# A change to a kernel

A Trainium2 kernel in Tile. Each change is traced through the code before it is run; then its result is given, and at the end why.

## The inputs

The reference program's inputs, by name, type and shape:

~~~text
x: float32 [32, 112, 256]
ctx_1024: float32 [32, 375, 256]
L0_attn_W_qkv: float32 [256, 768]
L0_attn_W_out: float32 [256, 256]
L0_xattn_Wq: float32 [256, 256]
L0_xattn_Wkv: float32 [256, 512]
L0_xattn_Wo: float32 [256, 256]
L0_xattn_rel_bias: float32 [32, 16]
L0_ffn_router_w: float32 [8, 256]
L0_ffn_gate_w: float32 [8, 256, 512]
L0_ffn_gate_b: float32 [8, 512]
L0_ffn_up_w: float32 [8, 256, 512]
L0_ffn_up_b: float32 [8, 512]
L0_ffn_down_w: float32 [8, 512, 256]
L0_ffn_down_b: float32 [8, 256]
~~~

## The kernel

This version passes the check below. Parts that the changes do not touch are left out, as marked.

~~~python
from contextlib import ExitStack
from functools import partial
import numpy as np
import concourse.bass as bass
import concourse.tile as tile
from concourse import mybir
from concourse.masks import make_identity
from concourse._compat import with_exitstack
F32 = mybir.dt.float32
I32 = mybir.dt.int32
AF = mybir.ActivationFunctionType
ALU = mybir.AluOpType
AX = mybir.AxisListType
PSUM = bass.MemoryType.PSUM
DRAM = bass.MemoryType.DRAM
B, S, D = 32, 112, 256
H, DH = 16, 16
K = 375
WINDOW = 64
NBUCKET = 32
E, FF = 8, 512
P = 128
GB = 4
NG = B // GB
GT = GB * S
KC = 125
NKC = K // KC
NC2 = D // P
NFC = FF // P
NREL = S + K - 1
MASKED = -1.0e30
FAR = 3.0e38
EPS = 1e-5
NX = 5
NWARM = 24
LAG = 4
CAP = B * S
EARLY = 6
NFIRST = 10
NPAIR = 14
NHALF = 15
NTAIL = 3
NT = NPAIR + NHALF
NB = 2 * NPAIR + NHALF
TOK = B * S
ROW = D + 1 + E
NONE = E * CAP
IN_ORDER = {mybir.EngineType.PE, mybir.EngineType.DVE, mybir.EngineType.Activation}
FILLS = 28
WROW = NC2 * FF * 2 + NFC * D + 2 * NFC
def _bucket(rel):
    n = abs(rel)
    starts = (12, 16, 23, 32, 46, 64, 91)
    b = n if n < 8 else 8 + sum(n >= s for s in starts)
    return b + (16 if rel > 0 else 0)
def _one_hot_buckets():
    t = np.zeros((NBUCKET, NREL), np.float32)
    for j in range(NREL):
        t[_bucket(K - 1 - j), j] = 1.0
    return t
def _head_parity():
    odd = (np.arange(P) // DH) % 2
    return np.stack([1 - odd, odd], 1).astype(np.float32)
@with_exitstack
def decoder_kernel(
    ctx: ExitStack,
    tc: tile.TileContext,
    x: bass.AP,
    ctx_t: bass.AP,
    w_qkv: bass.AP,
    w_out: bass.AP,
    wq: bass.AP,
    wkv: bass.AP,
    wo: bass.AP,
    rel_bias: bass.AP,
    router_t: bass.AP,
    expert_w: bass.AP,
    down_b: bass.AP,
    one_hot: bass.AP,
    parity: bass.AP,
    out: bass.AP,
):
    nc = tc.nc
    const = ctx.enter_context(tc.tile_pool(name="const", bufs=1))
    resid = ctx.enter_context(tc.tile_pool(name="resid", bufs=1))
    slots = ctx.enter_context(tc.tile_pool(name="slots", bufs=1, space=DRAM))
    xs = {}
    taken = resid.tile([P, E], F32, name="taken")
    xslots = slots.tile([NONE + 1, ROW], F32, name="xslots")
    def load_x(g):
        xs[g] = resid.tile([S, GB, D], F32, tag="x", name=f"x{g}", bufs=NX)
        nc.sync.dma_start(xs[g], x[g * GB:(g + 1) * GB].rearrange("b s d -> s b d"))
    load_x(0)
    ident = const.tile([P, P], F32, name="ident")
    make_identity(nc, ident)
    par = const.tile([P, 2], F32, name="par")
    nc.sync.dma_start(par, parity)
    loose = {}
    def pool_order():
        traced = nc.cur_bb.bb.instructions
        mark, before_these, these, group = traced[-1], [], [], None
        def queue():
            nonlocal mark, before_these, these, group
            k = len(traced)
            while traced[k - 1] is not mark:
                k -= 1
            mark = traced[-1]
            for ins in traced[k:]:
                if ins.engine != mybir.EngineType.Pool:
                    continue
                own = loose.get(ins.name)
                if own is None or own != group:
                    before_these, these, group = these or before_these, [], own
                these.append(ins)
                for other in before_these:
                    tc.add_manual_dep(
                        ins, other.name,
                        mybir.DependencyInfo(
                            mybir.DependencyClass.NoSync, mybir.DependencyReason.DATA
                        ),
                        reason="order",
                    )
        return queue
    keep = ctx.enter_context(tc.tile_pool(name="keep", bufs=1))
    small = ctx.enter_context(tc.tile_pool(name="small", bufs=3))
    dram = ctx.enter_context(tc.tile_pool(name="dram", bufs=1, space=DRAM))
    ps_sc = ctx.enter_context(tc.tile_pool(name="ps_sc", bufs=4, space=PSUM))
    ps_tr = ctx.enter_context(tc.tile_pool(name="ps_tr", bufs=2, space=PSUM))
    ps_pj = ctx.enter_context(tc.tile_pool(name="ps_pj", bufs=2, space=PSUM))
    def whole(name, shape, pattern, base=0, channel=0):
        i = keep.tile(shape, I32, tag="whole", name=f"{name}_i")
        nc.gpsimd.iota(i, pattern=pattern, base=base, channel_multiplier=channel)
        f = keep.tile(shape, F32, name=name)
        nc.gpsimd.tensor_copy(f, i)
        return f
    def over(v, shape, axis):
        return v.unsqueeze(axis).to_broadcast(shape)
    def row_of(ap):
        return bass.IndirectOffsetOnAxis(ap=ap, axis=0)
    with ExitStack() as att, ExitStack() as own_att:
        wpool = att.enter_context(tc.tile_pool(name="wpool", bufs=1))
        one = att.enter_context(tc.tile_pool(name="one", bufs=1))
        two = att.enter_context(tc.tile_pool(name="two", bufs=2))
        selfp = own_att.enter_context(tc.tile_pool(name="selfp", bufs=1, side="right"))
        def weight(name, ap, n, pool=wpool):
            t = pool.tile([P, NC2, n], F32, tag=name, name=name)
            nc.sync.dma_start(t, ap.rearrange("(c p) n -> p c n", p=P))
            return t
        w_qkv_sb = weight("w_qkv_sb", w_qkv, 3 * D, selfp)
        w_out_sb = weight("w_out_sb", w_out, D, selfp)
        hot = two.tile([NBUCKET, NREL], F32, tag="ct", name="hot")
        nc.sync.dma_start(hot, one_hot)
        rb = wpool.tile([NBUCKET, H], F32, name="rb")
        nc.sync.dma_start(rb, rel_bias)
        wq_sb = weight("wq_sb", wq, D, selfp)
        wkv_sb = weight("wkv_sb", wkv, 2 * D)
        wo_sb = weight("wo_sb", wo, D)
        rw_sb = keep.tile([P, NC2, 32], F32, name="rw_sb")
        db_sb = keep.tile([64, D], F32, name="db_sb")
        gates_sb = keep.tile([S, 2, 2, 32], F32, name="gates_sb")
# ... lines 161 to 167 left out
        neghalf = keep.tile([S, GB], F32, name="neghalf")
        nc.gpsimd.memset(neghalf, -0.5)
        normed = {}
        def first_norm():
            xg = xs[0]
            st = small.tile([S, GB, nc.vector.BN_STATS_DIM], F32, tag="st", name="st_first")
            mv = small.tile([S, GB, nc.vector.BN_AGGR_DIM], F32, tag="mv", name="mv_first")
            rstd = small.tile([S, GB], F32, tag="rstd", name="rstd_first")
            shift = small.tile([S, GB], F32, tag="shift", name="shift_first")
            xn = selfp.tile([S, GB, D], F32, tag="xn", name="xn_first")
# ... lines 178 to 201 left out
        warm = ps_pj.tile([P, P], F32, tag="pj", name="warm")
# ... lines 203 to 205 left out
        wmask = selfp.tile([S, S], F32, name="wmask")
# ... lines 207 to 215 left out
        before = keep.tile([S, E, E], F32, name="before")
# ... lines 217 to 221 left out
        earlier = keep.tile([S, S], F32, name="earlier")
# ... lines 223 to 227 left out
        ones = keep.tile([S, P], F32, name="ones")
# ... lines 229 to 231 left out
        zeros = wpool.tile([P, ROW], F32, name="zeros")
# ... lines 233 to 237 left out
        bias = wpool.tile([S, H, K], F32, name="bias")
        def spread_bias():
            vps = ps_pj.tile([P, 512], F32, tag="pj", name="vps")
            nc.tensor.matmul(vps[:H, :NREL], rb, hot, start=True, stop=True)
            by_rel = two.tile([H, NREL], F32, tag="ct", name="by_rel")
            nc.vector.tensor_copy(by_rel, vps[:H, :NREL])
            by_rel_d = dram.tile([H, NREL], F32, name="by_rel_d")
# ... lines 245 to 253 left out
        def follow(ins, others, reason):
            for other in others:
                tc.add_manual_dep(
                    ins, other.name,
                    mybir.DependencyInfo(mybir.DependencyClass.Sync, mybir.DependencyReason.DATA),
                    reason=reason,
                )
        def padded(name, rows, n, pool=wpool):
            t = pool.tile([rows, n, H, 2 * DH], F32, name=name)
            nc.gpsimd.memset(t, 0.0)
            nc.gpsimd.memset(t[:, :, :, DH:DH + 1], 1.0)
            return t
        v_self = padded("v_self", S, GB, selfp)
        outs = [one.tile([P, 2, 2, NC2, P], F32, name=f"outs{i}") for i in range(2)]
# ... lines 268 to 271 left out
        def norm(g, n, b2):
            xg = xs[g]
            if b2 == 0:
                normed[g, n] = (
                    small.tile([S, GB, nc.vector.BN_STATS_DIM], F32, tag="st", name=f"st{g}_{n}"),
                    small.tile([S, GB, nc.vector.BN_AGGR_DIM], F32, tag="mv", name=f"mv{g}_{n}"),
# ... lines 278 to 284 left out
            rstd = small.tile([S, GB], F32, tag="rstd", name=f"rstd{g}_{n}")
            shift = small.tile([S, GB], F32, tag="shift", name=f"shift{g}_{n}")
# ... lines 287 to 291 left out
        def scale(g, n, b2):
            if b2 == 0:
                tag, width = ("xr", ROW) if n == 3 else ("xn", D)
                pool = keep if n == 3 else selfp
                xn = pool.tile(
# ... lines 297 to 307 left out
        def norm_t(g, n, c):
            if c == 0:
                normed[g, n].append(keep.tile([P, NC2, GT], F32, tag="xnT", name=f"xnT{g}_{n}"))
            xn, xnT = normed[g, n]
            tp = ps_pj.tile([P, GB, S], F32, tag="pj", name=f"tp{g}_{n}_{c}")
            for b in range(GB):
                nc.tensor.transpose(tp[:, b, :], xn[:, b, c * P:(c + 1) * P], ident[:S, :S])
            nc.scalar.copy(xnT[:, c, :], tp.rearrange("p b s -> p (b s)"))
        def project(ps, w, xT):
            for k in range(NC2):
                nc.tensor.matmul(ps, w[:, k, :], xT[:, k, :], start=(k == 0), stop=(k == NC2 - 1))
        def by_parity(dst, ps, at_once=False):
            nc.scalar.mul(dst[:, 0, :], ps, par[:, 0:1])
            if at_once:
                nc.vector.tensor_scalar(dst[:, 1, :], ps, par[:, 1:2], None, op0=ALU.mult)
            else:
                nc.scalar.mul(dst[:, 1, :], ps, par[:, 1:2])
        def self_q(g, c):
            q = selfp.tile([P, GT], F32, tag=f"q_self{c}", name=f"q_self{g}_{c}")
            ps = ps_pj.tile([P, GT], F32, tag="pj", name=f"qps{g}_{c}")
            project(ps, w_qkv_sb[:, :, c * P:(c + 1) * P], normed[g, 1][1])
            nc.scalar.mul(q, ps, DH ** -0.5)
            self_in[g, c] = [q]
        def self_k(g, c):
            k = selfp.tile([P, 2, GT], F32, tag=f"k_self{c}", name=f"k_self{g}_{c}")
            ps = ps_pj.tile([P, GT], F32, tag="pj", name=f"kps{g}_{c}")
            project(ps, w_qkv_sb[:, :, D + c * P:D + (c + 1) * P], normed[g, 1][1])
            by_parity(k, ps, g == 0)
            self_in[g, c].append(k)
        def heads(v):
            return v.rearrange("q (h d) -> q h d", d=DH)
        def self_v(g, b2):
            xnT = normed[g, 1][1]
            ps = ps_pj.tile([S, 2, D], F32, tag="pj", name=f"vps{g}_{b2}")
# ... lines 342 to 352 left out
        def cross_queries(g, c):
            cross_q[g, c] = one.tile([P, 2, GT], F32, tag=f"q_cross{c}", name=f"q_cross{g}_{c}")
            ps = ps_pj.tile([P, GT], F32, tag="pj", name=f"q2ps{g}_{c}")
            project(ps, wq_sb[:, :, c * P:(c + 1) * P], normed[g, 2][1])
            by_parity(cross_q[g, c], ps, g == 0)
        def load_context(g, b):
            ct = two.tile([P, NC2, K], F32, tag="ct", name=f"ct{g}_{b}")
            nc.sync.dma_start(ct, ctx_t[g * GB + b].rearrange("(c p) k -> p c k", p=P))
            keys[g, b] = [ct]
        def cross_k(g, b, c):
            if c == 0:
                keys[g, b].append(two.tile([P, NC2, K], F32, tag="kT", name=f"kT{g}_{b}"))
            ct, kT = keys[g, b]
            ps = ps_pj.tile([P, K], F32, tag="pj", name=f"k2ps{g}_{b}_{c}")
            project(ps, wkv_sb[:, :, c * P:(c + 1) * P], ct)
            nc.scalar.copy(kT[:, c, :], ps)
        def cross_v(g, b, js):
            ct = keys[g, b][0]
            ps = ps_pj.tile([KC, len(js), D], F32, tag="pj", name=f"v2ps{g}_{b}_{js[0]}")
# ... lines 372 to 381 left out
        def scores(cross, selfs):
            name = "_".join(str(v) for part in (cross or (), *selfs) for v in part)
            w = two.tile([S, 4, K + S], F32, tag="w", name=f"w{name}", bufs=3)
            low = small.tile([S, 3, 4], F32, tag="low", name=f"low{name}")
            at = K if cross else 0
            sc = [ps_sc.tile([S, 512], F32, tag="sc", name=f"sc{name}_{r}") for r in range(4)]
# ... lines 388 to 397 left out
            if selfs:
                g, b, s = selfs[0]
                c, p = divmod(s, 2)
                n, at_b = len(selfs), slice(b * S, (b + 1) * S)
                q, k = self_in[g, c]
                for r in range(4):
# ... lines 404 to 409 left out
            if cross:
                spans.append((0, K))
            spans += [(at + i * S, at + (i + 1) * S) for i in range(len(selfs))]
            for r in range(4):
                for i, (lo, hi) in enumerate(spans):
                    if cross and i == 0:
                        c, p = divmod(cross[2], 2)
                        add = bias[:, 8 * c + 2 * r + p, :]
# ... lines 418 to 430 left out
        def weigh(cross, selfs, j, w):
            n = NKC if cross else 0
            if j == 0:
                name = "_".join(str(v) for part in (cross or (), *selfs) for v in part)
                wT = two.tile([KC, NKC + 1, 4, S], F32, tag="wT", name=f"wT{name}", bufs=3)
# ... lines 436 to 442 left out
            tp = ps_tr.tile([KC, 4, S], F32, tag="tr", name=f"{kind}tr{wT.name}_{j}")
# ... lines 444 to 446 left out
        def average(half, cross, own):
            sides = [("c", cross)] * bool(cross) + [("s", own)] * bool(own)
            av = ps_pj.tile(
                [P, len(sides), 2, S], F32, tag="pj",
                name="av" + "_".join(f"{k}{g}_{b}_{half}" for k, (g, b) in sides),
            )
            if half == 0:
                avs[cross, own] = outs.pop(0)
                outs.append(avs[cross, own])
            for i, (k, (g, b)) in enumerate(sides):
                for p in range(2):
                    wT, first = turned.pop((k, g, b, 2 * half + p))
                    n = NKC if k == "c" else 1
                    for j in range(n):
                        for r in range(4):
# ... lines 462 to 469 left out
                            )
            nc.scalar.copy(avs[cross, own][:, :len(sides), :, half, :S], av)
        queries = {}
        def divide(cross, own):
            out_t, n = avs[cross, own], bool(cross) + bool(own)
            by_q = one.tile([P, 2, 2, 8, 2 * DH], F32, tag="by_q", name=f"by_q{len(queries)}")
# ... lines 476 to 480 left out
            tot = small.tile([P, 32], F32, tag="tot_av", name=f"tot_av{len(queries)}")
# ... lines 482 to 487 left out
        def turn(cross, own):
            out_t, by_q, n = avs[cross, own], queries[cross, own], bool(cross) + bool(own)
            for i in range(n):
                nc.vector.transpose(
                    out_t[:, i, 0].rearrange("q c k -> q (c k)"),
                    by_q[:, i, :, :, 0:DH].rearrange("q p m d -> q m p d"),
                )
        def attended(cross, own):
# ... lines 496 to 498 left out
            ps = ps_pj.tile([S, len(sides), D], F32, tag="pj", name=f"ops{name}")
# ... lines 500 to 510 left out
        def logits(g):
            xnT = normed[g, 3][1]
            ps = ps_pj.tile([P, S], F32, tag="pj", name=f"lgps{g}")
            for k in range(NC2):
                for b in range(GB):
                    nc.tensor.matmul(
                        ps[32 * b:32 * b + 32, :], rw_sb[:, k, :], xnT[:, k, b * S:(b + 1) * S],
                        start=(k == 0), stop=(k == NC2 - 1),
                    )
            lT = small.tile([P, S], F32, tag="lT", name=f"lT{g}", bufs=1)
            nc.scalar.copy(lT, ps)
            probs[g] = lT
        def choose(g):
            ps = ps_pj.tile([S, GB, 32], F32, tag="pj", name=f"lg{g}")
            nc.tensor.transpose(ps.rearrange("s b e -> s (b e)"), probs[g], ident)
            lg = ps[:, :, :E]
            top = small.tile([S, GB], F32, tag="top", name=f"top{g}")
            pr = small.tile([S, GB, E], F32, tag="pr", name=f"pr{g}")
            nc.vector.tensor_reduce(top, lg, AX.X, ALU.max)
            nc.vector.tensor_tensor(
                pr, lg, top.unsqueeze(2).to_broadcast([S, GB, E]), op=ALU.subtract
            )
            nc.scalar.activation(pr, pr, AF.Exp)
            probs[g] = [pr]
        def share(g):
            pr = probs[g][0]
            tot = small.tile([S, GB], F32, tag="tot", name=f"tot{g}")
            nc.vector.tensor_reduce(tot, pr, AX.X, ALU.add)
            nc.vector.reciprocal(tot, tot)
            nc.gpsimd.tensor_tensor(
                pr, pr, tot.unsqueeze(2).to_broadcast([S, GB, E]), op=ALU.mult
            )
        def compare(g):
            pr = probs[g][0]
            mine = pr.unsqueeze(3).to_broadcast(four)
            other = pr.unsqueeze(2).to_broadcast(four)
            gt = small.tile(four, F32, tag="gt", name=f"gt{g}", bufs=1)
            eq = small.tile(four, F32, tag="eq", name=f"eq{g}", bufs=1)
            nc.vector.tensor_tensor(gt, other, mine, op=ALU.is_gt)
            nc.vector.tensor_tensor(eq, other, mine, op=ALU.is_equal)
            probs[g] += [gt, eq]
        def rank(g):
            share(g)
            compare(g)
        def front(g):
            pr, gt, eq = probs[g]
            nc.gpsimd.tensor_tensor(
                eq, eq, before.unsqueeze(1).to_broadcast(four), op=ALU.mult
            )
            nc.gpsimd.tensor_tensor(gt, gt, eq, op=ALU.add)
        def gate(g):
            pr, gt, _ = probs.pop(g)
            rank = small.tile([S, GB, E], F32, tag="rank", name=f"rank{g}", bufs=1)
            nc.vector.tensor_reduce(rank, gt, AX.X, ALU.add)
            picks = small.tile([S, 2, GB, E], F32, tag="picks", name=f"picks{g}", bufs=1)
            nc.gpsimd.tensor_scalar(picks[:, 0], rank, 0.5, None, op0=ALU.is_lt)
            nc.gpsimd.tensor_scalar(picks[:, 1], rank, 1.5, None, op0=ALU.is_lt)
            nc.gpsimd.tensor_tensor(pr, pr, picks[:, 1], op=ALU.mult)
            picked[g] = picks
            gates_of[g] = pr
        def total(g):
            pr = gates_of[g]
            tot2 = small.tile([S, GB], F32, tag="tot", name=f"tot2{g}")
            nc.vector.tensor_reduce(tot2, pr, AX.X, ALU.add)
            nc.gpsimd.tensor_scalar(tot2, tot2, 1e-9, None, op0=ALU.add)
            gates_of[g] = pr, tot2
# ... lines 577 to 589 left out
        def weight_gates(g):
            total(g)
            spread_gates(g)
        rows_of = {}
        def count(g):
            count = ps_pj.tile([P, 2, GB * E], F32, tag="pj", name=f"count{g}")
# ... lines 596 to 598 left out
            row = small.tile([S, GB, E], F32, tag="row", name=f"row{g}")
# ... lines 600 to 606 left out
        def address_parts(g):
            row, picks = rows_of[g], picked.pop(g)
            part = small.tile([S, 2, GB, E], F32, tag="part", name=f"part{g}", bufs=1)
            at = small.tile([S, 2, GB], F32, tag="at", name=f"at{g}")
            for k in range(2):
                nc.gpsimd.tensor_tensor(part[:, k], row, picks[:, k], op=ALU.mult)
            nc.gpsimd.tensor_tensor(part[:, 1], part[:, 1], part[:, 0], op=ALU.subtract)
            rows_of[g] = at, part
        def whole_address(g):
            at, part = rows_of[g]
            nc.vector.tensor_reduce(at, part, AX.X, ALU.add)
            to = small.tile([S, 2, GB], I32, tag="to", name=f"to{g}")
            nc.vector.tensor_copy(to, at)
            rows_of[g] = to
        def address(g):
            address_parts(g)
            whole_address(g)
        def send(g, b, ks=(0, 1)):
            to, xn = rows_of[g], normed[g, 3][0]
            for k in ks:
                sent = nc.gpsimd.indirect_dma_start(
                    out=xslots, out_offset=bass.IndirectOffsetOnAxis(
                        ap=to[:, k, b:b + 1], axis=0),
                    in_=xn[:, b, :], in_offset=None,
                )
                tc.declare_no_dep(sent.ins, group="sent", reason="rows differ")
                tc.add_to_no_dep_group("sent", sent.ins)
                all_sent.append(sent.ins)
                loose[sent.ins.name] = "sent"
        def blank(i, after):
            n = NONE // FILLS
            part = xslots[i * n:(i + 1) * n, :].rearrange("(p n) d -> p n d", p=P)
            filled = nc.sync.dma_start(part, zeros.unsqueeze(1).to_broadcast([P, n // P, ROW]))
            follow(filled.ins, [scored[after]], "not sooner")
        turned_gates = {}
        def turn_gates(g):
            tp = ps_pj.tile([64, 2, S], F32, tag="pj", name=f"gtp{g}")
            for i in range(2):
                nc.tensor.transpose(
                    tp[:, i, :], gates_sb[:, i].rearrange("s b e -> s (b e)"), ident[:S, :S]
                )
            gT = small.tile([64, 2, S], F32, tag="gT", name=f"gT{g}", bufs=1)
            nc.scalar.copy(gT, tp)
            turned_gates[g] = gT
        def down_bias(g):
            gT = turned_gates.pop(g)
            ps = [ps_pj.tile([S, 2, D], F32, tag="pj", name=f"dbps{g}_{b2}") for b2 in range(2)]
# ... lines 654 to 659 left out
            for b2 in range(2):
                half = xs[g][:, 2 * b2:2 * b2 + 2, :]
                nc.vector.tensor_tensor(half, half, ps[b2], op=ALU.add)
            mine = out[g * GT:(g + 1) * GT, :].rearrange("(b s) d -> s b d", s=S)
            nc.sync.dma_start(mine, xs[g])
        pairs, singles = slice(0, 2 * NPAIR), slice(2 * NPAIR, NB)
        edges = whole("edges", [P, E, CAP // P], [[0, E], [P, CAP // P]])
        evens = whole("evens", [P, E, CAP // P // 2], [[0, E], [2, CAP // P // 2]], base=2)
        region = whole("region", [P, E], [[CAP, E]])
        lane = whole("lane", [P, 1], [[0, 1]], channel=1)
        index = [whole("index_p", [P, NPAIR], [[1, NPAIR]])]
        index.append(whole("index_h", [P, NHALF], [[1, NHALF]]))
        slot_at = keep.tile([P, NB], F32, name="slot_at")
        beyond = keep.tile([P, NB], F32, name="beyond")
        for at_blocks, n, m in ((pairs, NPAIR, 2), (singles, NHALF, 1)):
            for t, step, base in ((slot_at, m * P, 0), (beyond, 0, TOK)):
                i = keep.tile([P, n, m], I32, tag="whole", name=f"of{m}_{base}_i")
# ... lines 677 to 682 left out
        upto = keep.tile([P, E, E], F32, name="upto")
# ... lines 684 to 689 left out
        in_tail = keep.tile([1, 1], I32, name="in_tail")
        def tmp(name, shape, tag=None, **kw):
            return keep.tile(shape, F32, tag=tag or name, name=f"{name}{len(plans)}", **kw)
        def marks(v, edges_, op, name):
            n = edges_.shape[-1]
            fills = tmp(f"fills_{name}", [P, E, n], "large")
            out_ = tmp(name, [P, E], bufs=2)
            nc.vector.tensor_tensor(fills, over(v, [P, E, n], 2), edges_, op=op)
            nc.vector.tensor_reduce(out_, fills, AX.X, ALU.add)
            return out_
        def lay_out(which, npair, nhalf, start, have, pairs_of, blocks_of):
            kinds = [(0, npair, slice(0, npair), 2)]
            if nhalf:
                kinds.append((1, nhalf, slice(npair, npair + nhalf), 1))
            nt = npair + nhalf
            ends, begins = tmp("ends", [P, 2, E]), tmp("begins", [P, 2, E])
            paired, left = tmp("paired", [P, E], bufs=2), tmp("left", [P, E])
            def in_order(k, counts):
                sums = tmp("sums", [P, E, E])
                nc.vector.tensor_tensor(sums, over(counts, [P, E, E], 1), upto, op=ALU.mult)
                nc.vector.tensor_reduce(ends[:, k], sums, AX.X, ALU.add)
                nc.vector.tensor_tensor(begins[:, k], ends[:, k], counts, op=ALU.subtract)
            in_order(0, pairs_of)
            nc.vector.tensor_scalar(ends[:, 0], ends[:, 0], float(npair), None, op0=ALU.min)
            nc.vector.tensor_scalar(begins[:, 0], begins[:, 0], float(npair), None, op0=ALU.min)
            nc.vector.tensor_tensor(paired, ends[:, 0], begins[:, 0], op=ALU.subtract)
            behind = tmp("behind", [P, 2, E])
            nc.vector.tensor_scalar(behind[:, 0], begins[:, 0], float(2 * P), None, op0=ALU.mult)
            yield
            if nhalf:
                nc.vector.scalar_tensor_tensor(
                    left, paired, -2.0, blocks_of, op0=ALU.mult, op1=ALU.add
                )
                in_order(1, left)
                nc.vector.tensor_scalar(
                    in_tail, ends[0:1, 1, E - 1:E], float(NTAIL - NHALF), 0.0,
                    op0=ALU.add, op1=ALU.max,
                )
                nc.vector.tensor_tensor(behind[:, 1], begins[:, 1], paired, op=ALU.subtract)
                nc.vector.tensor_tensor(behind[:, 1], behind[:, 1], paired, op=ALU.subtract)
                nc.vector.tensor_scalar(
                    behind[:, 1], behind[:, 1], float(P), None, op0=ALU.mult
                )
                yield
            own, past = tmp("own", [P, nt, E], bufs=2), tmp("past", [P, nt, E], "large")
            values = {"shift": tmp("shift_by", [P, 2, E]), "rest": tmp("rest_by", [P, 2, E])}
            for k, n, tiles_at, m in kinds:
                by = [P, n, E]
                i = over(index[k][:, :n], by, 2)
                nc.vector.tensor_tensor(
                    past[:, tiles_at], i, over(ends[:, k], by, 1), op=ALU.is_ge
                )
                nc.vector.tensor_tensor(
                    own[:, tiles_at], i, over(begins[:, k], by, 1), op=ALU.is_ge
                )
                nc.vector.tensor_tensor(
                    values["shift"][:, k], start, behind[:, k], op=ALU.subtract
                )
                nc.vector.tensor_tensor(values["rest"][:, k], have, behind[:, k], op=ALU.add)
            nc.vector.tensor_tensor(own, own, past, op=ALU.subtract)
            yield
            expert = tmp("expert", [P, nt])
            nc.vector.tensor_reduce(expert, past, AX.X, ALU.add)
            weigh_i = keep.tile([P, nt], I32, tag="weigh", name=f"weigh{which}", bufs=2)
            nc.vector.tensor_scalar(
                expert, expert, float(E - 1), float(P), op0=ALU.min, op1=ALU.mult
            )
            nc.vector.tensor_scalar(weigh_i, expert, lane[:, 0:1], None, op0=ALU.add)
            of_tile = {}
            for name in ("shift", "rest"):
                part = tmp(f"part_of_{name}", [P, nt, E], "large")
                for k, n, tiles_at, m in kinds:
                    nc.vector.tensor_tensor(
                        part[:, tiles_at], own[:, tiles_at],
                        over(values[name][:, k], [P, n, E], 1), op=ALU.mult,
                    )
                of_tile[name] = tmp(f"{name}_of", [P, nt])
                nc.vector.tensor_reduce(of_tile[name], part, AX.X, ALU.add)
            yield
            nb = 2 * npair + nhalf
            there, rows = tmp("there", [P, nb]), tmp("rows", [P, nb])
            for out_, op, v in ((there, ALU.is_lt, "rest"), (rows, ALU.add, "shift")):
                for k, n, tiles_at, m in kinds:
                    at = slice(k * 2 * npair, k * 2 * npair + n * m)
                    of = slice(k * 2 * NPAIR, k * 2 * NPAIR + n * m)
                    nc.vector.tensor_tensor(
                        out_[:, at].rearrange("p (i h) -> p i h", h=m),
                        slot_at[:, of].rearrange("p (i h) -> p i h", h=m),
                        over(of_tile[v][:, tiles_at], [P, n, m], 2), op=op,
                    )
            nc.vector.scalar_tensor_tensor(
                rows, rows, float(-NONE), there, op0=ALU.add, op1=ALU.mult
            )
            rows_i = keep.tile([P, nb], I32, tag="rows_i", name=f"rows_i{which}", bufs=2)
            nc.vector.tensor_scalar(rows_i, rows, float(NONE), None, op0=ALU.add)
            aside = tmp("aside", [P, nb], bufs=2)
            nc.vector.tensor_scalar(aside, there, -1.0, 1.0, op0=ALU.mult, op1=ALU.add)
            for k, n, tiles_at, m in kinds:
                at = slice(k * 2 * npair, k * 2 * npair + n * m)
                of = slice(k * 2 * NPAIR, k * 2 * NPAIR + n * m)
                nc.vector.tensor_tensor(aside[:, at], aside[:, at], beyond[:, of], op=ALU.mult)
            plans[which] = weigh_i, rows_i, aside, own, paired
        def first_plan():
            have = tmp("have", [P, E], bufs=2)
            nc.vector.tensor_tensor(have, taken, region, op=ALU.subtract)
            full = marks(have, edges[:, :, 2::2], ALU.is_ge, "pairs_of")
            yield
            yield from lay_out(0, NFIRST, 0, region, have, full, None)
        def later_plan():
            done = plans[0][4]
            start, have = tmp("start", [P, E]), tmp("have", [P, E], bufs=2)
            nc.vector.scalar_tensor_tensor(
                start, done, float(2 * P), region, op0=ALU.mult, op1=ALU.add
            )
            nc.vector.tensor_tensor(have, taken, start, op=ALU.subtract)
            blocks_of = marks(have, edges, ALU.is_gt, "blocks_of")
            pairs_of = marks(blocks_of, evens, ALU.is_ge, "pairs_of")
            yield
            yield from lay_out(1, NPAIR, NHALF, start, have, pairs_of, blocks_of)
        order = [(0, i, 2 * i, 2) for i in range(NFIRST)]
        halves = 0
        for i in range(NPAIR):
            if i < NPAIR - 1:
                order.append((1, i, 2 * i, 2))
            while halves * NPAIR < (i + 1) * (NHALF - NTAIL) and halves < NHALF - NTAIL - 1:
                order.append((1, NPAIR + halves, 2 * NPAIR + halves, 1))
                halves += 1
        body = len(order)
        order.append((1, NPAIR + halves, 2 * NPAIR + halves, 1))
        order.append((1, NPAIR - 1, 2 * NPAIR - 2, 2))
        for i in range(NPAIR + NHALF - NTAIL, NT):
            order.append((1, i, 2 * NPAIR + i - NPAIR, 1))
        pool_of, fetched = {}, {}
        def fetch_weights(k):
            which, i, first, n = order[k]
            weigh_i = plans[which][0]
            early = k < 2
            w = pool_of["early" if early else "wts"].tile(
                [P, WROW], F32, tag="w", name=f"w{k}", bufs=2 if early else 5
            )
            nc.gpsimd.indirect_dma_start(
                out=w, out_offset=None, in_=expert_w, in_offset=row_of(weigh_i[:, i:i + 1])
            )
            fetched.setdefault(k, {})["w"] = w
        def fetch_rows(k):
            which, i, first, n = order[k]
            rows_i = plans[which][1]
            early = k < 3
            xg = pool_of["early" if early else "work"].tile(
                [P, 2, ROW], F32, tag="xg", name=f"xg{k}", bufs=3 if early else 5
            )
            for h in range(n):
                got = nc.gpsimd.indirect_dma_start(
                    out=xg[:, h, :], out_offset=None, in_=xslots,
                    in_offset=row_of(rows_i[:, first + h:first + h + 1]),
                )
                follow(got.ins, all_sent[:2 * B * EARLY // NG] if which == 0 else all_sent, "rows")
            fetched.setdefault(k, {})["xg"] = xg
        def fetch(k):
            fetch_weights(k)
            fetch_rows(k)
        def target(k):
            which, i, first, n = order[k]
            aside, own = plans[which][2:4]
            xg, work = fetched[k]["xg"], pool_of["work"]
            to = work.tile([P, 2], I32, tag="to", name=f"to{k}")
            gates = work.tile([P, 2, E], F32, tag="gates", name=f"gates{k}")
            gate = work.tile([P, 2], F32, tag="gate", name=f"gate{k}")
            nc.vector.tensor_tensor(
                to[:, :n], xg[:, :n, D], aside[:, first:first + n], op=ALU.add
            )
            nc.vector.tensor_tensor(
                gates[:, :n], xg[:, :n, D + 1:], over(own[:, i], [P, n, E], 1), op=ALU.mult
            )
            nc.vector.tensor_reduce(gate[:, :n], gates[:, :n], AX.X, ALU.add)
            return to, gate
        def tiles_of(k, first=1):
            return pool_of["work" if k >= first else "early"]
        def once(k, n=1, first=1):
            return {} if k >= first else {"bufs": n}
        def hidden_of(k):
            return tiles_of(k).tile([P, NFC, 2 * P], F32, tag="hid", name=f"hid{k}", **once(k))
        def turned_in(k):
            n, xg = order[k][3], fetched[k]["xg"]
            tp = ps_tr.tile([P, NC2, 2 * P], F32, tag="tr", name=f"xtp{k}")
            for c in range(NC2):
                for h in range(n):
                    nc.tensor.transpose(
                        tp[:, c, h * P:(h + 1) * P], xg[:, h, c * P:(c + 1) * P], ident
                    )
            own = {"tag": "xT_end", "bufs": 1} if k == body else {"tag": "xT", **once(k, 2, 2)}
            xT = tiles_of(k, 2).tile([P, NC2, 2 * P], F32, name=f"xT{k}", **own)
            nc.vector.tensor_copy(xT[:, :, :n * P], tp[:, :, :n * P])
            return xT
        def hidden(k, xT, hid, f):
            st, w = order[k][3] * P, fetched[k]["w"]
            bias_at = 2 * NC2 * FF + NFC * D
            ps = ps_sc.tile([P, 2, 2 * P], F32, tag="sc", name=f"gu{k}_{f}")
            for m in range(2):
                for c in range(NC2):
                    lo = (m * NC2 + c) * FF + f * P
                    nc.tensor.matmul(
                        ps[:, m, :st], w[:, lo:lo + P], xT[:, c, :st],
                        start=(c == 0), stop=(c == NC2 - 1),
                    )
            sil = tiles_of(k).tile([P, 2 * P], F32, tag="sil", name=f"sil{k}_{f}", **once(k, 2))
            nc.scalar.activation(
                sil[:, :st], ps[:, 0, :st], AF.Silu, bias=w[:, bias_at + f:bias_at + f + 1]
            )
            nc.vector.scalar_tensor_tensor(
                hid[:, f, :st], ps[:, 1, :st], w[:, bias_at + NFC + f:bias_at + NFC + f + 1],
                sil[:, :st], op0=ALU.add, op1=ALU.mult,
            )
        def down(k, hid, to, gate):
            n, w = order[k][3], fetched.pop(k)["w"]
            py = ps_pj.tile([P, 2, D], F32, tag="pj", name=f"py{k}")
            for h in range(n):
                for f in range(NFC):
                    lo = 2 * NC2 * FF + f * D
                    nc.tensor.matmul(
                        py[:, h, :], hid[:, f, h * P:(h + 1) * P], w[:, lo:lo + D],
                        start=(f == 0), stop=(f == NFC - 1),
                    )
            y = pool_of["work"].tile([P, 2, D], F32, tag="y", name=f"y{k}")
            for h in range(n):
                nc.scalar.mul(y[:, h, :], py[:, h, :], gate[:, h:h + 1])
                added = nc.gpsimd.indirect_dma_start(
                    out=out, out_offset=row_of(to[:, h:h + 1]), in_=y[:, h, :], in_offset=None,
                    compute_op=ALU.add,
                )
                loose[added.ins.name] = k
                if h == 1:
                    tc.declare_no_dep(added.ins, last.ins, reason="tokens of one expert differ")
                last = added
        begun = []
        def begin():
            begun.extend((turned_in(0), hidden_of(0)))
        def go_on(f):
            hidden(0, *begun[:2], f)
        def begin_next():
            begun.append(turned_in(1))
        left_over = {}
        def experts():
            fetch_weights(2)
            fetch(3)
            ahead = {(2, 0): 4, (2, 1): 5, (3, 0): 6, (4, 0): 7}
            ahead |= {(k, 0): k + 3 for k in range(5, body - 1)}
            pending, xT = None, begun[2]
            for k in range(body):
                if (k, 0) in ahead:
                    fetch(ahead[k, 0])
                if k:
                    hid = hidden_of(k)
                    for f in range(NFC):
                        hidden(k, xT, hid, f)
                        if f == 1:
                            yield
                            if (k, 1) in ahead:
                                fetch(ahead[k, 1])
                else:
                    hid = begun[1]
                    yield
                to, gate = target(k)
                yield
                if k:
                    xT = turned_in(k + 1)
                if pending is not None:
                    down(*pending)
                pending = (k, hid, to, gate)
                if k == body - NTAIL:
                    left_over["n"] = nc.values_load(
                        in_tail[0:1, 0:1], min_val=0, max_val=NTAIL,
                        skip_runtime_bounds_check_because="at most so many are left",
                    )
            down(*pending)
            left_over["xT"] = xT
        def tail():
            with tc.If(left_over["n"] > 0, preferred_fallthrough_block=False):
                mine = range(body + 2, len(order))
                for k in mine:
                    fetch(k)
                for k in mine:
                    xT, hid = turned_in(k), hidden_of(k)
                    for f in range(NFC):
                        hidden(k, xT, hid, f)
                    down(k, hid, *target(k))
        def end():
            xT, pending = left_over["xT"], None
            for k in (body, body + 1):
                hid = hidden_of(k)
                for f in range(NFC):
                    hidden(k, xT, hid, f)
                    if pending and f == 0:
                        down(*pending)
                pending = (k, hid, *target(k))
                if k == body:
                    xT = turned_in(k + 1)
            down(*pending)
        steps, averages, items = {}, {}, {}
        def put(slot, fn, *args):
            steps.setdefault(slot, []).append(partial(fn, *args))
        late = {}
        def put_late(slot, fn, *args):
            late.setdefault(slot, []).append(partial(fn, *args))
        def put_norm(norm_at, norm_t_at, g, n, scale_at=None):
            for c in range(NC2):
                put_late(norm_at - 2 + c, norm, g, n, c)
                put(scale_at or norm_at + 1, scale, g, n, c)
                put(norm_t_at, norm_t, g, n, c)
        def put_self_inputs(g, norm_at, norm_t_at, at, v_at, scale_at=None):
            put_norm(norm_at, norm_t_at, g, 1, scale_at)
            for c in range(NC2):
                put(at[c], self_q, g, c)
                put(at[c], self_k, g, c)
                put(v_at[c], self_v, g, c)
        def put_queries(g, norm_at, norm_t_at, q_at):
            put_norm(norm_at, norm_t_at, g, 2)
            for c in range(NC2):
                put(q_at + c, cross_queries, g, c)
        def put_route(g, norm_at, norm_t_at):
            put_norm(norm_at, norm_t_at, g, 3)
            put(norm_t_at + 1, logits, g)
            route = [(fn,) for fn in (choose, rank, front, gate, weight_gates, count, address)]
            if g == NG - 1:
                route = (
                    (), (choose, share), (compare, front), (gate,), (total,),
                    (spread_gates, count, address_parts), (whole_address,),
                )
            for i, fns in enumerate(route):
                for fn in fns:
                    put_late(norm_t_at + 1 + i, fn, g)
            for b in range(GB):
                if g >= NG - 3:
                    put(norm_t_at + 8 + b, send, g, b)
                else:
                    for k in range(2):
                        put(norm_t_at + 8 + 2 * b + k, send, g, b, (k,))
            turn_at = 8 if g >= NG - 2 else 7
            put(norm_t_at + turn_at, turn_gates, g)
            put(norm_t_at + 10, down_bias, g)
        lead = 20
        slot_of = {}
        def place(slot, kind, *parts):
            cross, selfs = items.get(slot, (None, []))
            if kind == "c":
                cross = parts[0]
            else:
                selfs = list(parts)
            items[slot] = cross, selfs
            for part in parts:
                slot_of[kind, *part] = slot
        base = {g: lead + g * 4 * GB for g in range(NG + 1)}
        for b in range(GB):
            for c in range(NC2):
                for g, first in ((0, 0), (1, 9)):
                    place(first + 2 * b + c, "s", (g, b, 2 * c), (g, b, 2 * c + 1))
            for s in range(4):
                for g in range(NG):
                    place(base[g] + 4 * b + s, "c", (g, b, s))
                for g in range(2, NG):
                    place(base[g - 2] + LAG + 4 * b + s, "s", (g, b, s))
        for half in range(2):
            for kind in "cs":
                for g in range(NG):
                    for b in range(GB):
                        slot = slot_of[kind, g, b, 2 * half + 1] + 3
                        averages.setdefault((slot, half), {})[kind] = g, b
        for (slot, half), sides in averages.items():
            if half == 1:
                both = sides.get("c"), sides.get("s")
                put_late(slot, divide, *both)
                put_late(slot + 1, turn, *both)
                put_late(slot + 2, attended, *both)
        for i in range(FILLS):
            after = divmod(i // 4, GB) + (i % 4,)
            put(slot_of["c", *after], blank, i, after)
        batches = [(g, b) for g in range(NG) for b in range(GB)]
        for i, gb in enumerate(batches):
            prior = [slot_of["c", *batches[i - 1], s] for s in range(4)] if i else [15, 16, 17, 18]
            put(slot_of["c", *batches[i - 2], 1] if i > 1 else 0, load_context, *gb)
            put(prior[1], cross_k, *gb, 0)
            put(prior[2], cross_k, *gb, 1)
            put(prior[3], cross_v, *gb, (0, 1))
            put(slot_of["c", *gb, 0], cross_v, *gb, (2,))
        for c in range(NC2):
            put(-2, norm_t, 0, 1, c)
            for fn in (self_q, self_k):
                put(c - 1, fn, 0, c)
        for c in range(NC2):
            put(c, self_v, 0, c)
        put(-1, spread_bias)
        put_self_inputs(1, 1, 5, (7, 8), (10, 11))
        put_queries(0, 13, 17, 18)
        for g in range(NG):
            if g:
                put_route(g - 1, base[g] + 6, base[g] + 9)
            if g + 1 < NG:
                put_queries(g + 1, base[g] + 10, base[g] + 13, base[g] + 14)
            if g + 2 < NG:
                put_self_inputs(
                    g + 2, base[g] - 2 if g else 9, base[g] + 1, (base[g] + 2, base[g] + LAG),
                    (base[g] + 6, base[g] + 7), base[g] - 1,
                )
            if g >= NX:
                put(base[g - NX + 1] + 22, load_x, g)
        put_route(NG - 1, base[NG] + 5, base[NG] + 8)
        free_self, free_all = base[NG - 1], base[NG] + 5
        plan_at = {base[EARLY + 1] - 1: first_plan, base[NG] + 14: later_plan}
        for k in range(2):
            put(base[EARLY + 1] + 5 + 2 * k, fetch_weights, k)
            put(base[EARLY + 1] + 6 + 2 * k, fetch_rows, k)
        put(base[EARLY + 1] + 10, fetch_rows, 2)
        put(base[NG] + 1, begin)
# ... lines 1103 to 1108 left out
        with tc.manual_schedule(engines=IN_ORDER):
            queue_pool = pool_order()
            def do(part):
                part()
                queue_pool()
            planning, tiles = iter(()), iter(())
            for slot in range(min(steps), max(steps) + 1):
                if slot == free_self:
                    own_att.close()
                    pool_of["early"] = ctx.enter_context(
                        tc.tile_pool(name="early", side="right", reuse_waits="tile")
                    )
                if slot == free_all:
                    att.close()
                    for name, bufs in (("wts", 5), ("work", 3)):
                        pool_of[name] = ctx.enter_context(
                            tc.tile_pool(name=name, bufs=bufs, reuse_waits="tile")
# ... lines 1126 to 1132 left out
                if slot - 2 in items:
                    cross, selfs = items[slot - 2]
                    w = made.pop(slot - 2)
                    n = NKC * bool(cross) + len(selfs)
                    parts = [partial(weigh, cross, selfs, j, w) for j in range(n)]
                queue_pool()
# ... lines 1139 to 1144 left out
                for fn in steps.get(slot, []):
                    do(fn)
                    if rest and fn.func is not blank:
                        do(rest.pop(0))
                for part in rest:
# ... lines 1150 to 1164 left out
def kernel(**inputs):
# ... lines 1166 to 1168 left out
    def rows(w):
        n = w.shape[-1]
        return w.reshape(E, -1, P, n).transpose(0, 2, 1, 3).reshape(E * P, -1)
# ... lines 1172 to 1192 left out
    for name, v in feeds:
        v = np.ascontiguousarray(v)
        arrays[f"in_{name}_dram"] = v
        args.append(
            nc.dram_tensor(
# ... lines 1198 to 1200 left out
    args.append(nc.dram_tensor("out_0_dram", (TOK + 2 * P, D), F32, kind="ExternalOutput").ap())
# ... lines 1202 to 1206 left out
~~~

## The check

Each version is built for the chip and then run in the instruction-level simulator with its race detector on. The run must end, and the outputs must be finite and agree with the reference within bounds. A version can fail by a data race, a semaphore race, a deadlock, NaN or inf, wrong values, a read of memory that it has not written, or a refusal by the build. The simulator fills memory that was never written with NaN and refuses most reads of bytes that still belong to an earlier tile. Tile gives a tile its slot at its first write; tiles of one tag take their slots in the order in which the code first writes them, while other ready work may be reordered; a deadlock over slots is found when the kernel is built.

## Change 1, to the kernel above

~~~diff
--- before.py
+++ after.py
@@ -39,7 +39,7 @@
 NFIRST = 10
 NPAIR = 14
 NHALF = 15
-NTAIL = 3
+NTAIL = 4
 NT = NPAIR + NHALF
 NB = 2 * NPAIR + NHALF
 TOK = B * S
~~~

### Trace

1. The single hunk changes `NTAIL` from 3 to 4. Printed users are `in_tail`, the `order` loops, `body`, the tail range, the `values_load` position and its `max_val`. Through `order` it touches the tags `w`, `xg`, `xT`, `xT_end`, `hid`, `sil`, `to`, `gates`, `gate` and `y`, and the PSUM tags `tr`, `sc` and `pj`. No tile shape, bank count or pool size depends on it.

2. Does `order` still name every block once? The first ten entries are plan 0. In the later loop the cap is `NHALF - NTAIL - 1` = 10. At i=0, 0 < 11 appends half 0, then 14 < 11 fails. At i=6, 7*11 = 77, so halves reaches 6 (5*14 = 70 < 77, 84 is not). At i=12, 13*11 = 143 and the cap holds halves at 10. Thirteen pairs are appended (i=0 to 12). `body` = 10+13+10 = 33, formerly 34. Entry 33 is (1, 24, 38, 1), entry 34 is (1, 13, 26, 2), and entries 35 to 38 are tiles 25 to 28 with rows 39 to 42. The total is 39 entries. `NB` = 43 columns cover index 42. Each single appears once.

3. Does the branch condition match? `in_tail` is max(total singles + (4-15), 0), hence total - 11. The unconditional singles are 0 to 9 in the body and number 10 in `end`, eleven in all. With 11 blocks the tail is empty and is skipped; with 12 it runs. A total of at most 15 gives at most 4, the new `max_val`. The two sides move together.

4. Is any fetch missing? `ahead` has k from 5 to 31, fetching 8 to 34. Entries 33 and 34 are therefore fetched for `end`, and `tail` fetches 35 to 38. At k=32 `turned_in(33)` takes `xT_end`, since `k == body`. `end` uses 33 and 34 and builds xT for 34. No `fetched` key is read before it is set.

5. `values_load` now happens at k = 29, formerly 31. Could it precede the write of `in_tail`? Entry 10 is already from plan 1, and `fetch(10)` at k=7 indexes `plans[1]`, set at the end of `lay_out`, after the `in_tail` write. The read at k=29 is later in the trace and Tile tracks that dependency.

6. Slots in the tail: `for k in mine: fetch(k)` now first-writes four `w` and four `xg` before any tail compute, with five slots each. The driver that orders `tail` and `end` is left out. If `end` comes first, 33 and 34 are finished and four tiles fit in five.

7. If `tail` comes first, `w33`, `w34`, `xg33` and `xg34` stay live for `end`, so 35, 36 and 37 fill the five slots and `w38` finds none. Is that a cycle? A slot comes from whichever tile has been released, and Pool is not in `IN_ORDER`, while PE, DVE and Activation do not sit behind Pool. `w35` is last read by the PE matmuls of `down(35)`, whose inputs need only fetches already made. `xg35` is last read by `turned_in(35)` and `target(35)`. Those can run while `fetch(38)` waits, and then free a slot.

8. Does the Pool order from `queue_pool` close that into a cycle? It walks the block outside the `tc.If`, not the tail's; still, the scatter-adds of tail tile 35, traced later, may come behind `fetch(38)`. The release of `w35` needs the matmuls into `py35`, with two `pj` buffers, and not the add. `target(35)` needs a `to` slot of three; the older ones are released by adds of the body, ahead of the tail fetches. `y35` likewise. No edge returns to `fetch(38)` unless slots were given strictly in rotation, in which case `w38` would need `w33`, read only in `end`. The `xT_end` tag hints that something live crosses the tail, so this remains a real risk.

9. Other tags in the tail: `hid`, `xT` and `y` have three buffers for four tiles, but each is consumed before the one three later, as `sil` already does with twelve tiles. `to38` waits on the add of 35, which follows `fetch(38)`; that fetch depends only on `w35` and `xg35`, so the chain runs forward. Each `xg` is written by its own gather over the rows that are read. Space is unchanged.

10. Weighing: counts, indices and the branch threshold agree. The riskiest access is the first write of `w38`; the slot freed by `down(k, hid, *target(k))` for k=35 serves it if slots come from the free ones. The forecast is a pass, with a deadlock over the `w` slots as the leading alternative.

Verdict before the run: it passes the check (chance of passing: 60 in 100).

### Result

The version deadlocked.

~~~text
DeadlockException: Deadlock detected!
Tile w35_14484 (needed by I-14483, BassTileConditionalBlock from kernel.py::967) is waiting for a slot of tag 'w' of pool 'wts' (bufs=5); only 2 of that tag's slots are held (by w33_14273, w34_14335), but this control-flow block can't start until as many are free as its body uses.
If the tiles on a line above must be live at the same time, raise bufs= for their tag or give some of them another tag.
  line 1202, in kernel: with tile.TileContext(nc) as tc:
~~~

## Trying a fix

The message says that the conditional block at `kernel.py::967` cannot start: tag `w` of pool `wts` has five slots, `w33` and `w34` hold two, and three are free. `NTAIL = 4` sets this off. `for k in mine: fetch(k)` now writes four tiles, `w35` to `w38`, so four must be free at entry, not after `down(35)` as step 7 hoped. `w33` and `w34` are read only in `end`, which likely comes after `tail`. The same count fails for `xg`: five slots, `xg33` and `xg34` read by `end`, four gathers. A repair can supply one more slot of each. The pool `early` has two `w` and three `xg` slots, last used by entries 0 to 2, so the last entry can go there without widening `wts` or `work`.

~~~diff
--- before.py
+++ after.py
@@ -824,5 +824,5 @@
             which, i, first, n = order[k]
             weigh_i = plans[which][0]
-            early = k < 2
+            early = k < 2 or k == len(order) - 1
             w = pool_of["early" if early else "wts"].tile(
                 [P, WROW], F32, tag="w", name=f"w{k}", bufs=2 if early else 5
@@ -835,5 +835,5 @@
             which, i, first, n = order[k]
             rows_i = plans[which][1]
-            early = k < 3
+            early = k < 3 or k == len(order) - 1
             xg = pool_of["early" if early else "work"].tile(
                 [P, 2, ROW], F32, tag="xg", name=f"xg{k}", bufs=3 if early else 5
~~~

The block then takes three `w` and three `xg` slots beside the two held of each, five in all, and one of each from `early`, whose tiles and `bufs` keep their sizes, so space is unchanged. The remaining risk is the fourth `hid`, `xT`, `to`, `gates`, `gate` and `y` over three buffers. Each follows the last use of the one three earlier, as `sil` already does, and no add is needed for `fetch(38)`. Chance of passing: 82 in 100.

The patched version passed the check.

The run confirms that the patched version passes, though not on a chip. The patch cures the fault: the branch finds its slots at entry, the tail keeps four entries, and the patch adds no edge by hand. No overlap that the tail had is given up. The `xg` line was not tested alone, so a shortage there is likely, not proven. That `end` comes after `tail` rested on left-out lines and agrees with the message.

## Why change 1 failed

The deciding rule is the message's own: a control-flow block waits until as many slots of a tag are free as its body uses. Tiles held across the block therefore add to the slots that its body uses, and a release inside it cannot help it to start. The body may write more tiles than a tag has slots where no tile of that tag is held across it: the sixteen `sil` tiles of the tail pass with three slots.

With `NTAIL = 3` in the starting kernel, `body` was 34. Entries 34 and 35 were kept for `end`, and 36 to 38 took the three `w` slots left, so 2 + 3 met `bufs` of 5 with nothing to spare.

On a chip. The build stops while the instructions are being ordered, so no program exists and nothing reaches a chip.

The trace in hindsight. Step 7 counted the live tiles rightly, then assumed that "Those can run while `fetch(38)` waits, and then free a slot", as if the branch could start on part of its slots. The printed `with tc.If(left_over["n"] > 0, ...)` encloses every fetch and compute of the tail, and such a block is scheduled as one unit.

Step 8 is false in making the danger depend on slots "given strictly in rotation"; no rotation is needed. Step 6's harmless case, `end` first, was not the one met. The separate `xT_end` tag, which step 8 noticed, already pointed to values kept across the tail. Step 9's claim that `fetch(38)` "depends only on `w35` and `xg35`", and step 10's that the slot freed by `down` for k=35 serves `w38`, repeat the error of step 7. The counts in steps 2 to 5 hold.

To carry over. When a change makes a `tc.If` body use more tiles of one tag while others of that tag are held across the block, add those to the tiles held across and compare the sum with `bufs`. Do not count on a release inside the block to let the block start.
